# A change to a kernel

A Trainium2 kernel in Tile. Each change is traced through the code before it is run; then its result is given, and at the end why.

## The inputs

The reference program's inputs, by name, type and shape:

~~~text
x: float32 [16, 1024, 256]
adj: int32 [16, 1024, 1024]
L0_gnn_Wq: float32 [256, 256]
L0_gnn_bq: float32 [256]
L0_gnn_Wk: float32 [256, 256]
L0_gnn_bk: float32 [256]
L0_gnn_Wv: float32 [256, 256]
L0_gnn_bv: float32 [256]
L0_gnn_Wo: float32 [256, 256]
L0_gnn_bo: float32 [256]
L1_gnn_a_0: float32 [256, 1]
L1_gnn_a_1: float32 [256, 1]
L1_gnn_a_2: float32 [256, 1]
L1_gnn_a_3: float32 [256, 1]
~~~

## The kernel

This version passes the check below.

~~~python
from contextlib import ExitStack
import concourse.bass as bass
import concourse.tile as tile
from concourse import mybir
from concourse.masks import make_identity
from concourse._compat import with_exitstack
F32 = mybir.dt.float32
F32R = mybir.dt.float32r
BF16 = mybir.dt.bfloat16
I32 = mybir.dt.int32
U16 = mybir.dt.uint16
AF = mybir.ActivationFunctionType
ALU = mybir.AluOpType
AX = mybir.AxisListType
P = 128
HEADS = 8
HD = 32
GROUP = 4
N_KINDS = 4
EPS = 1e-5
SLOPE = 0.2
NEG_INF = -9000000000000000.0
MASKED = -1e30
MIXED = (0, 1, 4, 5)
BY_BLOCKS = {7: (0, 1), 0: (4, 5)}
def by_blocks(t):
    return BY_BLOCKS.get(t, MIXED)
def place_of(h):
    return (h // 2 % 2) * P + (h // 4) * 2 * HD + (h % 2) * HD
FLOOR = 1e28
def by_chunk(place):
    return place.rearrange("p (c n) -> p c n", n=P)
@with_exitstack
def gnn_kernel(
    ctx: ExitStack,
    tc: tile.TileContext,
    x: bass.AP,
    adj: bass.AP,
    wq: bass.AP,
    bq: bass.AP,
    wk: bass.AP,
    bk: bass.AP,
    wv: bass.AP,
    bv: bass.AP,
    wo: bass.AP,
    bo: bass.AP,
    a_0: bass.AP,
    a_1: bass.AP,
    a_2: bass.AP,
    a_3: bass.AP,
    out: bass.AP,
):
    nc = tc.nc
    B, N, D = x.shape
    NT = N // P
    NC = D // P
    SCALE = HD ** (-0.5)
    HALF = 512
    NB = P // HD
    LAG = NT + 1
    LEAD = NT + 1
    KEY_STEPS = (6, 9, 10, 13, 16, 20, 22, 24)
    KEPT = LAG + 1
    const = ctx.enter_context(tc.tile_pool(name="const", bufs=1))
    graph = ctx.enter_context(tc.tile_pool(name="graph", bufs=2))
    keys = ctx.enter_context(tc.tile_pool(name="keys", bufs=1))
    work = ctx.enter_context(tc.tile_pool(name="work", bufs=2))
    ptp = ctx.enter_context(tc.tile_pool(name="ptp", bufs=7))
    dram = ctx.enter_context(tc.tile_pool(name="dram", bufs=2, space=bass.MemoryType.DRAM))
    small = ctx.enter_context(tc.tile_pool(name="small", bufs=4))
    ps_s = ctx.enter_context(tc.tile_pool(name="ps_s", bufs=1, space=bass.MemoryType.PSUM))
    ps_tr = ctx.enter_context(tc.tile_pool(name="ps_tr", bufs=2, space=bass.MemoryType.PSUM))
    ps_acc = ctx.enter_context(tc.tile_pool(name="ps_acc", bufs=2, space=bass.MemoryType.PSUM))
    banks = [ps_acc.tile([P, 2, D], F32, tag=f"acc{i}", name=f"acc{i}", bufs=1) for i in range(2)]
    sums_place, brief, early, late = (banks[i // 2][:, i % 2, :] for i in range(4))
    sides = [ps_s.tile([P, N], F32, tag=f"s{i}", name=f"s{i}") for i in range(2)]
    ident = const.tile([P, P], F32, name="ident")
    make_identity(nc, ident)
    less_half = const.tile([P, 1], F32, name="less_half")
    nc.vector.memset(less_half, -0.5)
    bq_t = const.tile([P, NC], F32, name="bq_t")
    bk_t = const.tile([P, NC], F32, name="bk_t")
    a_t = const.tile([P, NC, N_KINDS], F32, name="a_t")
    bv_t = const.tile([P, D], F32, name="bv_t")
    bo_t = const.tile([P, D], F32, name="bo_t")
    def load_biases():
        with nc.allow_non_contiguous_dma(reason="a few hundred elements, once"):
            nc.sync.dma_start(out=bq_t, in_=bq.rearrange("(c p) -> p c", p=P))
            nc.sync.dma_start(out=bk_t, in_=bk.rearrange("(c p) -> p c", p=P))
            for k, a in enumerate((a_0, a_1, a_2, a_3)):
                nc.sync.dma_start(out=a_t[:, :, k], in_=a.rearrange("(c p) o -> p (c o)", p=P))
        for i in range(2):
            nc.sync.dma_start(
                out=bv_t[:, i * P : (i + 1) * P].rearrange("p (r d) -> p r d", r=2),
                in_=bv.rearrange("(r i d) -> i r d", i=2, r=2)[i].partition_broadcast(P),
            )
        nc.sync.dma_start(out=bo_t, in_=bo.partition_broadcast(P))
    weight_rows = {}
    def load_weights():
        for w, name in ((wq, "wqT"), (wk, "wkT"), (wv, "wvT"), (wo, "woT")):
            weight_rows[name] = work.tile([P, NC, D], F32, tag="p", name=f"{name}_rows", bufs=4)
            nc.sync.dma_start(out=weight_rows[name], in_=w.rearrange("(c p) f -> p c f", p=P))
    def transposed_weight(name, copy=nc.vector.tensor_copy):
        rows = weight_rows[name]
        wt = const.tile([P, NC, D], F32, name=name)
        tr = ps_tr.tile([P, 4, P], F32, tag="tr", name=f"{name}_tr")
        for fc in range(NC):
            for oc in range(NC):
                nc.tensor.transpose(tr[:, fc * NC + oc, :], rows[:, oc, fc * P : (fc + 1) * P], ident)
        if name == "wvT":
            for fc in range(NC):
                nc.vector.tensor_copy(
                    wt[:, fc].rearrange("p (i r d) -> p r i d", i=2, r=2),
                    tr[:, fc * NC : (fc + 1) * NC].rearrange("p r (i d) -> p r i d", i=2),
                )
        else:
            copy(wt.rearrange("p c f -> p (c f)"), tr.rearrange("p c f -> p (c f)"))
        return wt
    def norm_of(mv):
        g = nc.gpsimd
        n = mv.shape[1]
        def place(name, dtype=F32):
            if n <= 4:
                return small.tile([P, 4], dtype, tag=name, name=name)[:, :n]
            places.append(name)
            return many[:, len(places) * n - n : len(places) * n].bitcast(dtype)
        places = []
        if n > 4:
            many = work.tile([P, D], F32, tag="wide", name="many", bufs=1)
        ve = place("ve")
        g.tensor_scalar(ve, mv[:, :, 1], EPS, None, ALU.add)
        r = place("r")
        g.tensor_tensor(r, ve, less_half.to_broadcast([P, n]), ALU.pow)
        shift = place("shift")
        g.tensor_tensor(shift, mv[:, :, 0], r, ALU.mult)
        g.tensor_scalar(shift, shift, -1.0, None, ALU.mult)
        return r, shift
    def stats_place(n):
        if n > 4:
            return work.tile([P, n, nc.vector.BN_AGGR_DIM], F32, tag="h0", name="mv", bufs=1)
        return small.tile([P, 4, nc.vector.BN_AGGR_DIM], F32, tag="mv", name="mv")[:, :n, :]
    def stats_of(xt, mv):
        st = small.tile([P, nc.vector.BN_STATS_DIM], F32, tag="bnst")
        nc.vector.bn_stats(out=st, in_=xt)
        nc.vector.bn_aggr(out=mv, in_=st)
    qds, kds, vs, keysets, weights = {}, {}, {}, {}, {}
    class Piece:
        def __init__(self, b, first, n=1):
            self.b, self.first, self.n = b, first, n
            self.cols = slice(first * P, (first + n) * P)
            self.projected, self.halved, self.queries = [], [], []
            self.tags = ("xin", "h0", "hT", "halves", "hTm") if n == 1 else ("pT", "pT", "pT", "p", "blocks")
        def buffer(self, i, shape, dtype=F32):
            tag = self.tags[i]
            if tag == "pT":
                return ptp.tile(shape, dtype, tag=tag, name=tag)
            bufs = {"p": 4, "blocks": 3, "halves": 2 if self.n == 1 else 4, "qt": 2, "xin": 2}.get(tag, 1)
            return work.tile(shape, dtype, tag=tag, name=tag, bufs=bufs)
        def load(self, queue=nc.gpsimd):
            self.x = self.buffer(0, [P, self.n, D])
            queue.dma_start(
                out=self.x, in_=x[self.b, self.cols, :].rearrange("(t p) d -> p t d", p=P)
            )
        def stats(self):
            mv = stats_place(self.n)
            for t in range(self.n):
                stats_of(self.x[:, t, :], mv[:, t, :])
            self.norm = norm_of(mv)
        def normed(self):
            r, shift = self.norm
            self.h = self.buffer(1, [P, self.n, D])
            for t in range(self.n):
                nc.scalar.activation(
                    self.h[:, t, :], self.x[:, t, :], AF.Relu,
                    bias=shift[:, t : t + 1], scale=r[:, t : t + 1],
                )
        def turn(self):
            self.hT = self.buffer(2, [P, NC, self.n * P])
            self.hTm = self.buffer(4, [P, NC, self.n * P])
            for c in range(NC):
                if self.n > 1:
                    tr = ps_tr.tile([P, self.n, P], F32, tag="tr", name="trn0")
                elif c == 0:
                    tr = by_chunk(late)
                for t in range(self.n):
                    nc.tensor.transpose(
                        tr[:, c if self.n == 1 else t, :], self.h[:, t, c * P : (c + 1) * P], ident
                    )
                if self.n > 1:
                    nc.scalar.copy(self.hT[:, c, :], tr.rearrange("p t n -> p (t n)"))
                    nc.vector.tensor_copy(
                        self.hTm[:, c, :].rearrange("p (t k b) -> p t k b", t=self.n, b=NB),
                        tr.rearrange("p t (b k) -> p t k b", b=NB),
                    )
            self.h_ps = tr
        def turned(self):
            nc.scalar.copy(self.hT, self.h_ps)
            nc.scalar.copy(
                self.hTm.rearrange("p c (k b) -> p c k b", b=NB),
                self.h_ps.rearrange("p c (b k) -> p c k b", b=NB),
            )
        def project(self, which, oc):
            wT, bias = ((weights["wkT"], bk_t), (weights["wqT"], bq_t))[which]
            b, w = self.b, self.n * P
            if b not in kds:
                kds[b] = dram.tile([NC, P, 2, N], F32, tag="kd", name=f"kd_{b}")
            if b not in qds and which == 1:
                qds[b] = dram.tile([NT, NC, P, 2, 2, P], F32, tag="qd", name=f"qd_{b}")
            if self.n > 1:
                ps = ps_tr.tile([P, w], F32, tag="tr", name="proj")
            else:
                ps = (brief, early)[which][:, oc * P : (oc + 1) * P]
            for fc in range(NC):
                nc.tensor.matmul(
                    ps,
                    lhsT=wT[:, fc, oc * P : (oc + 1) * P],
                    rhs=(self.hT, self.hTm)[which][:, fc, :],
                    start=(fc == 0),
                    stop=(fc == NC - 1),
                )
            self.projected.append((which, oc, ps, bias))
        def high(self):
            which, oc, ps, bias = self.projected.pop(0)
            halves = self.buffer(3, [P, 2 * self.n * P], F32R)
            order = "p (w t n) -> p w t n" if which == 0 else "p (t w n) -> p w t n"
            parts = halves.rearrange(order, w=2, n=P)
            ps = ps.rearrange("p (t n) -> p t n", n=P)
            nc.scalar.activation(parts[:, 0], ps, AF.Identity, bias=bias[:, oc : oc + 1])
            self.halved.append((which, oc, ps, bias, halves, parts))
        def split(self):
            which, oc, ps, bias, halves, parts = self.halved.pop(0)
            nc.vector.scalar_tensor_tensor(
                parts[:, 1], ps, bias[:, oc : oc + 1], parts[:, 0].bitcast(F32), ALU.add, ALU.subtract
            )
            halves = halves.bitcast(F32)
            if which == 0:
                self.write_keys(oc, halves, nc.sync)
            elif self.n > 1:
                to = qds[self.b][self.first : self.first + self.n, oc]
                for twice in range(2):
                    (nc.sync, nc.scalar)[twice].dma_start(
                        out=to[:, :, twice].rearrange("t p w n -> p t (w n)"),
                        in_=halves.rearrange("p (t x) -> p t x", t=self.n),
                    )
            else:
                self.queries.append((oc, halves))
        def raised(self, which):
            self.full = work.tile([P, NC, P], F32, tag="wide", name="full", bufs=1)
            for _ in range(NC):
                _, oc, ps, bias = self.projected.pop(0)
                nc.scalar.activation(self.full[:, oc], ps, AF.Identity, bias=bias[:, oc : oc + 1])
        def halve(self, which):
            halves = self.buffer(3, [P, NC, 2, P], F32R)
            nc.gpsimd.tensor_copy(halves[:, :, 0], self.full)
            nc.gpsimd.tensor_tensor(halves[:, :, 1], self.full, halves[:, :, 0].bitcast(F32), ALU.subtract)
            places = [(oc, halves[:, oc].bitcast(F32).rearrange("p w n -> p (w n)")) for oc in range(NC)]
            if which == 0:
                for oc, place in places:
                    self.write_keys(oc, place, nc.gpsimd)
            else:
                self.queries = places
        def write_queries(self):
            for oc, halves in self.queries:
                nc.gpsimd.dma_start(
                    out=qds[self.b][self.first, oc].rearrange("p u w n -> p u (w n)"),
                    in_=halves.unsqueeze(1).to_broadcast([P, 2, 2 * P]),
                )
        def write_keys(self, oc, halves, queue):
            queue.dma_start(
                out=kds[self.b][oc, :, :, self.cols],
                in_=halves.rearrange("p (w n) -> p w n", w=2),
            )
        def values(self):
            b = self.b
            if b not in vs:
                vs[b] = graph.tile([P, NT, D], F32, tag="v", name=f"v_{b}")
            for t in range(self.n):
                ps = late if self.n == 1 else ps_tr.tile([P, D], F32, tag="tr", name="vproj")
                self.vproj = ps
                for i, hT in enumerate((self.hTm, self.hT)):
                    for fc in range(NC):
                        nc.tensor.matmul(
                            ps[:, i * P : (i + 1) * P],
                            lhsT=hT[:, fc, t * P : (t + 1) * P],
                            rhs=weights["wvT"][:, fc, i * P : (i + 1) * P],
                            start=(fc == 0),
                            stop=(fc == NC - 1),
                        )
                if self.n > 1:
                    self.biased(t)
        def biased(self, t=0):
            nc.vector.tensor_tensor(vs[self.b][:, self.first + t, :], self.vproj, bv_t, ALU.add)
    def load_key(b, h):
        kt = keys.tile([P, N], F32R, tag=f"k{h}", name=f"k{h}_{b}")
        c, r = divmod(h, GROUP)
        nc.sync.dma_start(
            out=kt.bitcast(F32),
            in_=kds[b][c, r * HD : (r + 1) * HD]
            .rearrange("d w n -> (d w) n").unsqueeze(1).to_broadcast([2 * HD, 2, N]),
        )
        keysets.setdefault(b, {})[h] = kt
    def mixed(rows):
        return rows.rearrange("(b k) n -> k b n", b=NB)
    def in_order(rows):
        return rows.rearrange("(k b) n -> b k n", b=NB)
    def blocks_of(p):
        blocks = work.tile([P, NB, NT, HD], F32, tag="blocks", bufs=3)
        nc.vector.transpose(blocks.rearrange("p b j q -> p j b q"), p)
        return blocks.rearrange("p b j q -> p b (j q)")
    def placed(blocks, pT):
        for a in range(NB):
            nc.sync.dma_start(
                out=pT[:, a * NT * HD : (a + 1) * NT * HD], in_=blocks[a * HD : (a + 1) * HD]
            )
        return pT.rearrange("p (a j q) -> p j a q", a=NB, j=NT)
    h1s, x1ds, masks = {}, {}, {}
    h1T = const.tile([P, NC, N], F32, name="h1T")
    mirror = const.tile([P, NT // 2, NT // 2, P], F32, name="mirror")
    def mirrored(t, first, end):
        half = NT // 2
        if t >= half:
            return [mirror[:, first - t - 1 : end - t - 1, t - half, :]]
        places = []
        for j in range(first, min(end, half)):
            row, at = (half - 1, t) if j == half - 1 else (half - 2, t + j - 1)
            places.append(mirror[:, row, at : at + 1, :])
        if end > half:
            places.append(mirror[:, t, max(first, half) - half : end - half, :])
        return places
    def mirrored_block(t, j):
        return mirrored(t, j, j + 1)[0][:, 0, :]
    kinds_seen = const.tile([P, B * NT], F32, name="kinds_seen")
    class Attend:
        def __init__(self, b, t):
            self.b, self.t = b, t
            self.rows = slice(t * P, (t + 1) * P)
            self.probs, self.turned = {}, {}
            self.second = (1, 3, 5, 7) if b * NT + t < LAG else (4, 6)
        def load_queries(self):
            self.qt = work.tile([P, HEADS, P], F32R, tag="qt")
            q = qds[self.b][self.t].rearrange("c (r d) u w n -> (d u w) (c r) n", d=HD)
            nc.sync.dma_start(out=self.qt.bitcast(F32), in_=q)
        def load(self):
            self.adj = work.tile([P, N], I32, tag="adj", bufs=1)
            (nc.gpsimd if self.b + self.t else nc.sync).dma_start(
                out=self.adj, in_=mixed(adj[self.b, self.rows, :])
            )
        def load_nodes(self):
            self.xb = work.tile([P, D], F32, tag="xb", bufs=1)
            nc.gpsimd.dma_start(out=self.xb, in_=mixed(x[self.b, self.rows, :]))
        def mask(self):
            nc.gpsimd.tensor_scalar(self.neg, self.adj, 0.0, MASKED, ALU.is_equal, ALU.mult)
            self.sums = small.tile([P, HEADS], F32, tag="sums")
        def add_bias(self):
            nc.gpsimd.tensor_tensor(self.xb, self.xb, bo_t, ALU.add)
        def flag(self):
            i = self.b * NT + self.t
            self.neg = work.tile([P, N], BF16, tag="neg", bufs=KEPT)
            masks[self.b, self.t] = self.neg
            nc.scalar.activation(
                self.neg, self.adj, AF.Square, bias=less_half, accum_out=kinds_seen[:, i : i + 1]
            )
        def scores(self, h):
            self.ps = sides[h in self.second]
            for nh in range(N // HALF):
                cols = slice(nh * HALF, (nh + 1) * HALF)
                nc.tensor.matmul(
                    self.ps[:, cols],
                    lhsT=self.qt[:, h, :],
                    rhs=keysets[self.b][h][:, cols],
                    start=True,
                    stop=True,
                )
        def softmax_max(self, h):
            p = work.tile([P, N], F32, tag="p", bufs=4)
            nmx = small.tile([P, 1], F32, tag="nmx")
            nc.vector.tensor_tensor_reduce(
                out=p, in0=sides[h in self.second], in1=self.neg, scale=-SCALE, scalar=FLOOR,
                op0=ALU.add, op1=ALU.min, accum_out=nmx,
            )
            self.probs[h] = (p, nmx)
        def softmax_exp(self, h):
            p, nmx = self.probs[h]
            to, of = p, p
            if (h in MIXED) != (h in by_blocks(self.t)):
                was = p
                p = work.tile([P, N], F32, tag="p", bufs=4)
                orders = "p (j q b) -> p j b q", "p (j b q) -> p j b q"
                if h not in MIXED:
                    orders = "p (j b q) -> p j q b", "p (j q b) -> p j q b"
                to, of = (a.rearrange(order, b=NB, q=HD) for a, order in zip((p, was), orders))
                self.probs[h] = p, nmx
            nc.scalar.activation(to, of, AF.Exp, bias=nmx, scale=-1.0, accum_out=self.sums[:, h : h + 1])
        def turn(self, h, half):
            if half == 0:
                self.turned[h] = ptp.tile([P, NT, P], F32, tag="pT", name="pT")
            copy = nc.vector.tensor_copy if h in MIXED else nc.scalar.copy
            turn_half(self.probs[h][0], self.turned[h], half, copy)
        def turn_blocks(self, h):
            self.blocks = blocks_of(self.probs[h][0])
        def place_blocks(self, h):
            self.turned[h] = placed(self.blocks, ptp.tile([P, N], F32, tag="pT", name="pT"))
        def reciprocals(self):
            rec = small.tile([P, HEADS], F32, tag="rec")
            nc.vector.tensor_scalar(rec, self.sums, 1e-30, None, ALU.max)
            nc.vector.reciprocal(rec, rec)
            self.wide = work.tile([P, HEADS, HD], F32, tag="wide", bufs=1)
            nc.gpsimd.tensor_copy(self.wide, rec.unsqueeze(2).to_broadcast([P, HEADS, HD]))
        def turn_reciprocals(self):
            self.rec_ps = by_chunk(brief)
            for g in range(NC):
                heads = self.wide[:, g * GROUP : (g + 1) * GROUP, :]
                nc.tensor.transpose(self.rec_ps[:, g, :], heads.rearrange("p g d -> p (g d)"), ident)
        def turned_reciprocals(self):
            self.recT = work.tile([P, NC, P], F32, tag="x1b", bufs=1)
            nc.scalar.copy(self.recT, self.rec_ps)
        def combine(self, g):
            for j in range(NT):
                for r in range(GROUP):
                    h = g * GROUP + r
                    nc.tensor.matmul(
                        sums_place[r * HD : (r + 1) * HD, g * P : (g + 1) * P],
                        lhsT=vs[self.b][:, j, place_of(h) : place_of(h) + HD],
                        rhs=self.turned[h][:, j],
                        start=(j == 0),
                        stop=(j == NT - 1),
                    )
        def combined(self):
            self.oT = work.tile([P, NC, P], F32, tag="h0", bufs=1)
            nc.vector.tensor_tensor(self.oT, by_chunk(sums_place), self.recT, ALU.mult)
        def output(self):
            self.y = brief
            for g in range(NC):
                nc.tensor.matmul(
                    self.y, lhsT=self.oT[:, g, :], rhs=weights["woT"][:, g, :], start=(g == 0), stop=(g == NC - 1)
                )
        def residual(self):
            self.x1 = work.tile([P, D], F32, tag="x1", bufs=1)
            nc.vector.tensor_tensor(self.x1, self.y, self.xb, ALU.add)
        def keep(self):
            if self.t == 0:
                x1ds[self.b] = dram.tile([N, D], F32, tag=f"x1d{self.b}", name=f"x1d_{self.b}", bufs=1)
            nc.sync.dma_start(out=x1ds[self.b][self.rows, :], in_=self.x1)
        def normed(self):
            if self.t == 0:
                h1s[self.b] = graph.tile([P, NT, D], F32, tag="h1", name=f"h1_{self.b}")
            r, shift = self.norm
            nc.scalar.activation(
                h1s[self.b][:, self.t, :], self.x1, AF.Relu, bias=shift[:, 0:1], scale=r[:, 0:1]
            )
        def turn_normed(self):
            tr = by_chunk(brief)
            for c in range(NC):
                nc.tensor.transpose(tr[:, c, :], h1s[self.b][:, self.t, c * P : (c + 1) * P], ident)
            self.h1_ps = tr
        def turned_normed(self):
            nc.scalar.copy(
                h1T[:, :, self.rows].rearrange("p c (b k) -> p c b k", b=NB),
                self.h1_ps.rearrange("p c (k b) -> p c b k", b=NB),
            )
    def norms(tile_0, piece):
        both = [(a, x) for a, x in ((tile_0, tile_0 and tile_0.x1), (piece, piece and piece.x[:, 0, :])) if a]
        if both:
            mv = stats_place(len(both))
            for i, (_, xt) in enumerate(both):
                stats_of(xt, mv[:, i, :])
            r, shift = norm_of(mv)
            for i, (a, _) in enumerate(both):
                a.norm = r[:, i : i + 1], shift[:, i : i + 1]
    def turn_half(p, pT, half, copy=nc.scalar.copy):
        tr = ps_tr.tile([P, 4, P], F32, tag="tr", name="trp")
        for j in range(4):
            jj = half * 4 + j
            nc.tensor.transpose(tr[:, j, :], p[:, jj * P : (jj + 1) * P], ident)
        copy(pT[:, half * 4 : half * 4 + 4, :], tr)
    class Edges:
        def __init__(self, b, t, last=False):
            self.b, self.t, self.last = b, t, last
            self.rows = slice(t * P, (t + 1) * P)
            self.side = sides[t % 2 if last else 1]
            self.tags = {"sel": ("p", 4), "pT1": ("pT", 7)} if last else {}
            if last and t % 2:
                self.tags |= {"ha": ("hT", 1), "x1b": ("x1", 1), "h0": ("xb", 1)}
            self.sums = (late if t % 2 else sums_place) if last else early
        def buffer(self, tag, shape):
            tag, bufs = self.tags.get(tag, (tag, 1))
            return (ptp if tag in ("pT", "pT1") else work).tile(shape, F32, tag=tag, name=tag, bufs=bufs)
        def prepare(self):
            self.ha = self.buffer("ha", [P, NC, P])
            for c in range(NC):
                nc.gpsimd.tensor_scalar(
                    self.ha[:, c].rearrange("p (k b) -> p k b", b=NB),
                    h1T[:, c, self.rows].rearrange("p (b k) -> p k b", b=NB),
                    a_t[:, c, 0:1], 0.0, ALU.mult, ALU.add,
                )
        def score(self, nh):
            first, end = nh * NT // 2, (nh + 1) * NT // 2
            for j in range(first, min(end, self.t)):
                block = self.side[:, j * P : (j + 1) * P]
                nc.tensor.transpose(
                    block.rearrange("p (b k) -> p k b", b=NB), mirrored_block(j, self.t), ident
                )
            cols = slice(max(first, self.t) * P, end * P)
            if self.t < end:
                for c in range(NC):
                    nc.tensor.matmul(
                        self.side[:, cols],
                        lhsT=self.ha[:, c, :],
                        rhs=h1T[:, c, cols],
                        start=(c == 0),
                        stop=(c == NC - 1),
                    )
        def keep(self, nh):
            first, end = max(nh * NT // 2, self.t + 1), (nh + 1) * NT // 2
            for place in mirrored(self.t, first, end) if first < end else ():
                width = place.shape[1]
                blocks = self.side[:, first * P : (first + width) * P]
                nc.scalar.copy(
                    place.rearrange("p j (k b) -> p j k b", b=NB),
                    blocks.rearrange("p (j b k) -> p j k b", b=NB, k=HD),
                )
                first += width
        def softmax_max(self):
            self.sel = self.buffer("sel", [P, N])
            self.top = small.tile([P, 1], F32, tag="top")
            nc.vector.tensor_tensor_reduce(
                out=self.sel, in0=self.side, in1=masks[self.b, self.t], scale=-SLOPE, scalar=3e38,
                op0=ALU.add, op1=ALU.min, accum_out=self.top,
            )
        def bend(self):
            if not self.last:
                self.less = work.tile([P, N], F32, tag="less", name="less", bufs=1)
                nc.scalar.activation(self.less, self.sel, AF.Relu, scale=1 - 1 / SLOPE)
        def leak(self):
            self.nmx = small.tile([P, 1], F32, tag="nmx1")
            if self.last:
                for to, y in ((self.nmx, self.top), (self.sel, self.sel)):
                    nc.vector.scalar_tensor_tensor(to, y, 1 / SLOPE, y, ALU.mult, ALU.min)
            else:
                less = small.tile([P, 1], F32, tag="less1")
                nc.gpsimd.tensor_scalar(less, self.top, 0.0, 1 / SLOPE - 1, ALU.min, ALU.mult)
                nc.gpsimd.tensor_tensor(self.nmx, self.top, less, ALU.add)
                nc.gpsimd.tensor_tensor(self.sel, self.sel, self.less, ALU.subtract)
        def softmax_exp(self):
            self.total = small.tile([P, 1], F32, tag="total")
            nc.scalar.activation(
                self.sel, self.sel, AF.Exp, bias=self.nmx, scale=-1.0, accum_out=self.total
            )
        def load_nodes(self):
            self.x1 = self.buffer("x1b", [P, D])
            nc.gpsimd.dma_start(out=self.x1, in_=x1ds[self.b][self.rows, :])
        def turn_blocks(self):
            self.blocks = blocks_of(self.sel)
        def place_blocks(self):
            self.pT = placed(self.blocks, self.buffer("pT1", [P, N]))
        def gather(self, half):
            for j in range(half * NT // 2, (half + 1) * NT // 2):
                for a in range(NB):
                    nc.tensor.matmul(
                        self.sums[a * HD : (a + 1) * HD, :], lhsT=self.pT[:, j, a], rhs=h1s[self.b][:, j, :],
                        start=(j == 0), stop=(j == NT - 1),
                    )
        def store(self):
            rec = small.tile([P, 1], F32, tag="rec1")
            nc.vector.reciprocal(rec, self.total)
            ot = self.buffer("h0", [P, D])
            nc.vector.scalar_tensor_tensor(ot, self.sums, rec, self.x1, ALU.mult, ALU.add)
            nc.sync.dma_start(out=mixed(out[self.b, self.rows, :]), in_=ot)
    def layer_1_of_kinds(b):
        h1 = graph.tile([P, NT, D], F32, tag="h1", name=f"h1g_{b}")
        for t in range(NT):
            rows = slice(t * P, (t + 1) * P)
            xt = work.tile([P, D], F32, tag="x1", bufs=1)
            nc.sync.dma_start(out=xt, in_=in_order(x1ds[b][rows, :]))
            mv = stats_place(1)
            stats_of(xt, mv[:, 0, :])
            r, shift = norm_of(mv)
            nc.scalar.activation(h1[:, t, :], xt, AF.Relu, bias=shift[:, 0:1], scale=r[:, 0:1])
            tr = by_chunk((early, brief)[t % 2])
            for c in range(NC):
                nc.tensor.transpose(tr[:, c, :], h1[:, t, c * P : (c + 1) * P], ident)
            nc.scalar.copy(h1T[:, :, rows], tr)
        for t in range(NT):
            rows = slice(t * P, (t + 1) * P)
            at = work.tile([P, N], I32, tag="adj", bufs=1)
            nc.sync.dma_start(out=at, in_=adj[b, rows, :])
            xt = work.tile([P, D], F32, tag="x1b", bufs=1)
            nc.sync.dma_start(out=xt, in_=in_order(x1ds[b][rows, :]))
            code = work.tile([P, N], BF16, tag="neg", bufs=KEPT)
            nc.gpsimd.tensor_scalar(code, at, 5.0, 0.0, ALU.min, ALU.max)
            sel = work.tile([P, N], F32, tag="sel", bufs=1)
            nc.vector.memset(sel, NEG_INF)
            for k in range(N_KINDS):
                ha = work.tile([P, NC, P], F32, tag="ha", bufs=1)
                for c in range(NC):
                    nc.gpsimd.tensor_scalar(
                        ha[:, c], h1T[:, c, rows], a_t[:, c, k : k + 1], 0.0, ALU.mult, ALU.add
                    )
                is_k = work.tile([P, N], U16, tag="neg", bufs=KEPT)
                nc.vector.tensor_scalar(is_k, code, float(k + 1), None, ALU.is_equal)
                e = sides[k % 2]
                for nh in range(N // HALF):
                    cols = slice(nh * HALF, (nh + 1) * HALF)
                    for c in range(NC):
                        nc.tensor.matmul(
                            e[:, cols], lhsT=ha[:, c, :], rhs=h1T[:, c, cols],
                            start=(c == 0), stop=(c == NC - 1),
                        )
                nc.vector.copy_predicated(sel, is_k, e)
            nc.vector.scalar_tensor_tensor(sel, sel, SLOPE, sel, ALU.mult, ALU.max)
            nmx = small.tile([P, 1], F32, tag="nmx1")
            nc.vector.tensor_reduce(nmx, sel, AX.X, ALU.max, negate=True)
            total = small.tile([P, 1], F32, tag="total")
            nc.scalar.activation(sel, sel, AF.Exp, bias=nmx, scale=1.0, accum_out=total)
            pT = ptp.tile([P, NT, P], F32, tag="pT1", name="pT1g", bufs=1)
            for half in range(2):
                turn_half(sel, pT, half)
            o = late
            for j in range(NT):
                nc.tensor.matmul(o, lhsT=pT[:, j, :], rhs=h1[:, j, :], start=(j == 0), stop=(j == NT - 1))
            rec = small.tile([P, 1], F32, tag="rec1")
            nc.vector.reciprocal(rec, total)
            ot = work.tile([P, D], F32, tag="h0", bufs=1)
            nc.vector.scalar_tensor_tensor(ot, o, rec, xt, ALU.mult, ALU.add)
            nc.sync.dma_start(out=out[b, rows, :], in_=ot)
    def attend_of(s):
        return Attend(*divmod(s, NT)) if 0 <= s < B * NT else None
    def edges_of(s):
        s -= LAG
        return Edges(*divmod(s, NT), s >= (B - 1) * NT) if 0 <= s < B * NT else None
    def piece_of(s):
        s += LEAD
        return Piece(*divmod(s, NT)) if s < B * NT else None
    with tc.manual_schedule():
        first = [Piece(0, 0, 4), Piece(0, 4, 4)]
        piece_was, piece_next = Piece(1, 0), piece_of(0)
        now, nxt = attend_of(0), attend_of(1)
        for piece in first:
            piece.load(nc.sync)
        load_weights()
        piece_was.load(nc.sync)
        now.load()
        load_biases()
        piece_next.load(nc.sync)
        for piece in first:
            piece.stats()
        for name in ("wqT", "wkT"):
            weights[name] = transposed_weight(name, nc.scalar.copy)
        def projected(piece, which):
            for oc in range(NC):
                piece.project(which, oc)
                piece.high()
                piece.split()
        first[0].normed()
        first[0].turn()
        first[1].normed()
        projected(first[0], 1)
        for name in ("wvT", "woT"):
            weights[name] = transposed_weight(name)
        first[1].turn()
        projected(first[0], 0)
        now.load_queries()
        projected(first[1], 0)
        for h in range(4):
            load_key(0, h)
        projected(first[1], 1)
        for h in range(4, HEADS):
            load_key(0, h)
        piece_was.stats()
        piece_was.normed()
        now.flag()
        now.mask()
        nxt.load()
        first[0].values()
        piece, edge, edge_was = piece_next, None, None
        piece.stats()
        piece_was.turn()
        piece_was.turned()
        for oc in range(NC):
            piece_was.project(0, oc)
        piece_was.raised(0)
        gone = was = None
        for s in range(B * NT + 1):
            b, t = divmod(s, NT)
            def load_keys(h, end):
                if t == NT - 1 and b + 1 < B and 2 * h + end in KEY_STEPS:
                    load_key(b + 1, KEY_STEPS.index(2 * h + end))
                if t == 0 and 0 < b < B and 2 * (HEADS + h) + end in KEY_STEPS:
                    load_key(b, KEY_STEPS.index(2 * (HEADS + h) + end))
            nxt2, edge_nxt, piece_nxt = attend_of(s + 2), edges_of(s + 1), piece_of(s + 1)
            for h in range(HEADS):
                ending, eh = (now, h - 1) if h >= 1 else (was, HEADS - 1)
                turning, th = (now, h - 2) if h >= 2 else (was, HEADS + h - 2)
                load_keys(h, 0)
                if now:
                    now.scores(h)
                if h == 0 and piece_was:
                    piece_was.halve(0)
                if s == 0 and h == 1:
                    first[1].values()
                if h == 3 and edge:
                    edge.softmax_max()
                if now:
                    now.softmax_max(h)
                if h == 5:
                    if was:
                        was.residual()
                    norms(was, piece_nxt)
                if h == 1 and edge:
                    edge.keep(0)
                if h == 2 and gone:
                    gone.turned_normed()
                if ending:
                    ending.softmax_exp(eh)
                if h == 3 and was:
                    was.turned_reciprocals()
                if h == 3 and edge:
                    edge.bend()
                    edge.keep(1)
                if h == 3:
                    if was:
                        was.combine(1)
                    if piece_was:
                        piece_was.biased()
                    if was:
                        was.combined()
                if h == 5 and piece:
                    piece.turn()
                    piece.turned()
                if turning and th in by_blocks(turning.t):
                    turning.turn_blocks(th)
                    turning.place_blocks(th)
                elif turning:
                    turning.turn(th, 0)
                    turning.turn(th, 1)
                if h == 0:
                    if edge:
                        edge.score(0)
                    if gone:
                        gone.normed()
                    if edge_was:
                        edge_was.turn_blocks()
                        edge_was.place_blocks()
                if h == 1:
                    if gone:
                        gone.turn_normed()
                    if piece_was:
                        piece_was.project(1, 0)
                        piece_was.project(1, 1)
                    if was:
                        was.reciprocals()
                    if piece_nxt:
                        piece_nxt.load()
                if h == 2:
                    if edge:
                        edge.score(1)
                    if piece_was:
                        piece_was.values()
                    if was:
                        was.turn_reciprocals()
                        was.add_bias()
                if h == 3:
                    if nxt:
                        nxt.load_queries()
                    if edge:
                        edge.leak()
                    if edge_was:
                        edge_was.load_nodes()
                    if nxt:
                        nxt.flag()
                        nxt.mask()
                if h == 4:
                    if was:
                        was.output()
                    if piece_was:
                        piece_was.raised(1)
                        piece_was.halve(1)
                    if piece:
                        piece.normed()
                    if piece_was:
                        piece_was.write_queries()
                    if edge_nxt:
                        edge_nxt.prepare()
                    if nxt2:
                        nxt2.load()
                if h == 6:
                    if edge:
                        edge.softmax_exp()
                    if was:
                        was.keep()
                    if now:
                        now.load_nodes()
                if h == 7:
                    if piece:
                        piece.project(0, 0)
                        piece.project(0, 1)
                    if edge_was:
                        edge_was.gather(0)
                        edge_was.gather(1)
                        edge_was.store()
                    if piece:
                        piece.raised(0)
                    if now:
                        now.combine(0)
                load_keys(h, 1)
            gone, was, now, nxt = was, now, nxt, nxt2
            edge_was, edge = edge, edge_nxt
            piece_was, piece = piece, piece_nxt
        gone.normed()
        gone.turn_normed()
        gone.turned_normed()
        tiles = [edge_was, edge] + [edges_of(B * NT + LAG - NT + t) for t in range(1, NT)]
        for i in range(1, len(tiles) + 2):
            edge = tiles[i] if i < len(tiles) else None
            if edge:
                edge.score(0)
                edge.score(1)
            if i <= len(tiles):
                tiles[i - 1].turn_blocks()
                tiles[i - 1].place_blocks()
            if i >= 3:
                tiles[i - 3].store()
            if i >= 2:
                tiles[i - 2].load_nodes()
            if edge:
                edge.keep(0)
                edge.keep(1)
                edge.softmax_max()
                edge.bend()
                edge.leak()
                edge.softmax_exp()
            if i + 1 < len(tiles):
                tiles[i + 1].prepare()
            if i >= 2:
                tiles[i - 2].gather(0)
                tiles[i - 2].gather(1)
        tiles[-1].store()
        seen = small.tile([P, B], F32, tag="seen", bufs=1)
        nc.vector.tensor_reduce(seen, kinds_seen.rearrange("p (b t) -> p b t", t=NT), AX.X, ALU.max)
        turned = ps_tr.tile([B, P], F32, tag="tr", name="seenT")
        nc.tensor.transpose(turned, seen, ident)
        most = small.tile([B, 1], F32, tag="most", bufs=1)
        nc.vector.tensor_reduce(most, turned, AX.X, ALU.max)
        row = ps_tr.tile([1, B], F32, tag="tr", name="row")
        nc.tensor.transpose(row, most, ident[:B, :B])
        top = small.tile([1, B + 1], F32, tag="tops", bufs=1)
        nc.vector.tensor_copy(top[:, :B], row)
        nc.vector.tensor_reduce(top[:, B : B + 1], top[:, :B], AX.X, ALU.max)
        other = small.tile([1, B + 1], I32, tag="other", bufs=1)
        nc.vector.tensor_scalar(other, top, N / 4 + 1.0, None, ALU.is_gt)
    def found(i):
        return nc.values_load(
            other[0:1, i : i + 1], min_val=0, max_val=1,
            skip_runtime_bounds_check_because="the result of a comparison is 0 or 1",
        )
    with tc.If(found(B) > 0):
        for b in range(B):
            with tc.If(found(b) > 0):
                layer_1_of_kinds(b)
_INS = [
    "x", "adj",
    "L0_gnn_Wq", "L0_gnn_bq", "L0_gnn_Wk", "L0_gnn_bk", "L0_gnn_Wv", "L0_gnn_bv", "L0_gnn_Wo", "L0_gnn_bo",
    "L1_gnn_a_0", "L1_gnn_a_1", "L1_gnn_a_2", "L1_gnn_a_3",
]
def kernel(**inputs):
    import numpy as np
    import concourse.bacc as bacc
    from concourse.bass_utils import run_bass_kernel_spmd
    nc = bacc.Bacc("TRN2", target_bir_lowering=False, num_devices=1)
    arrays, args = {}, []
    for name in _INS:
        a = np.ascontiguousarray(inputs[name])
        arrays[f"in_{name}"] = a
        args.append(nc.dram_tensor(f"in_{name}", a.shape, mybir.dt.from_np(a.dtype), kind="ExternalInput").ap())
    shape = inputs["x"].shape
    args.append(nc.dram_tensor("out_0", shape, F32, kind="ExternalOutput").ap())
    with tile.TileContext(nc) as tc:
        gnn_kernel(tc, *args)
    r = run_bass_kernel_spmd(nc, [arrays], core_ids=[0])
    return r.results[0]["out_0"]
~~~

## The check

Each version is built for the chip and then run in the instruction-level simulator with its race detector on. The run must end, and the outputs must be finite and agree with the reference within bounds. A version can fail by a data race, a semaphore race, a deadlock, NaN or inf, wrong values, a read of memory that it has not written, or a refusal by the build. The simulator fills memory that was never written with NaN and refuses most reads of bytes that still belong to an earlier tile. Tile gives a tile its slot at its first write; tiles of one tag take their slots in the order in which the code first writes them, while other ready work may be reordered; a deadlock over slots is found when the kernel is built. The race detector takes semaphore waits and drains, with what follows from them, as order. Queue order serves between TensorE's matmuls and transposes, except in the row-tile case below; on another engine it does not order a compute instruction's write after an earlier compute instruction's read, whatever the distance. It also counts as data races, when nothing orders them, two engines on one PSUM bank and 32-partition quadrant, reads included; two matmuls from different row tiles of one tiling mode into one bank and quadrant; and two Pool instructions in which different Q7 cores both read or both write the same 16 partitions, the cores being counted from each operand's start partition. A wait on an engine's compute instruction covers its earlier compute instructions. Most reads of SBUF or PSUM bytes last written under another tensor's name are refused, padding included.

## Change 1, to the kernel above

~~~diff
--- before.py
+++ after.py
@@ -181,7 +181,7 @@
                 if self.n > 1:
                     tr = ps_tr.tile([P, self.n, P], F32, tag="tr", name="trn0")
                 elif c == 0:
-                    tr = by_chunk(late)
+                    tr = ps_tr.tile([P, 4, P], F32, tag="tr", name="trh")[:, :NC]
                 for t in range(self.n):
                     nc.tensor.transpose(
                         tr[:, c if self.n == 1 else t, :], self.h[:, t, c * P : (c + 1) * P], ident
@@ -426,7 +426,7 @@
                         stop=(j == NT - 1),
                     )
         def combined(self):
-            self.oT = work.tile([P, NC, P], F32, tag="h0", bufs=1)
+            self.oT = self.recT
             nc.vector.tensor_tensor(self.oT, by_chunk(sums_place), self.recT, ALU.mult)
         def output(self):
             self.y = brief
@@ -700,12 +700,12 @@
                     first[1].values()
                 if h == 3 and edge:
                     edge.softmax_max()
-                if now:
-                    now.softmax_max(h)
-                if h == 5:
+                if h == 6:
                     if was:
                         was.residual()
                     norms(was, piece_nxt)
+                if now:
+                    now.softmax_max(h)
                 if h == 1 and edge:
                     edge.keep(0)
                 if h == 2 and gone:
@@ -714,16 +714,13 @@
                     ending.softmax_exp(eh)
                 if h == 3 and was:
                     was.turned_reciprocals()
+                if h == 3 and piece_was:
+                    piece_was.raised(1)
                 if h == 3 and edge:
                     edge.bend()
                     edge.keep(1)
-                if h == 3:
-                    if was:
-                        was.combine(1)
-                    if piece_was:
-                        piece_was.biased()
-                    if was:
-                        was.combined()
+                if h == 3 and t and piece_was:
+                    piece_was.biased()
                 if h == 5 and piece:
                     piece.turn()
                     piece.turned()
@@ -764,17 +761,20 @@
                         nxt.load_queries()
                     if edge:
                         edge.leak()
-                    if edge_was:
-                        edge_was.load_nodes()
+                    if piece_was:
+                        piece_was.halve(1)
                     if nxt:
                         nxt.flag()
                         nxt.mask()
                 if h == 4:
                     if was:
-                        was.output()
-                    if piece_was:
-                        piece_was.raised(1)
-                        piece_was.halve(1)
+                        was.combine(1)
+                    if not t and piece_was:
+                        piece_was.biased()
+                    if was:
+                        was.combined()
+                    if edge_was:
+                        edge_was.gather(0)
                     if piece:
                         piece.normed()
                     if piece_was:
@@ -783,7 +783,16 @@
                         edge_nxt.prepare()
                     if nxt2:
                         nxt2.load()
+                if h == 5:
+                    if was:
+                        was.output()
+                    if edge_was:
+                        edge_was.load_nodes()
                 if h == 6:
+                    if piece:
+                        piece.project(0, 0)
+                        piece.project(0, 1)
+                        piece.raised(0)
                     if edge:
                         edge.softmax_exp()
                     if was:
@@ -791,15 +800,9 @@
                     if now:
                         now.load_nodes()
                 if h == 7:
-                    if piece:
-                        piece.project(0, 0)
-                        piece.project(0, 1)
                     if edge_was:
-                        edge_was.gather(0)
                         edge_was.gather(1)
                         edge_was.store()
-                    if piece:
-                        piece.raised(0)
                     if now:
                         now.combine(0)
                 load_keys(h, 1)
~~~

### Trace

1. Diff, in order.
- `turn`, n==1: transposes go to a `tr`-tagged PSUM tile, `[:, :NC]`, instead of `late`.
- `combined`: `oT` is now `recT` (tag `x1b`, bufs 1), not a new `h0` tile.
- `residual`/`norms`: from h=5 to h=6, ahead of `softmax_max(6)`.
- `raised(1)`: from h=4 to h=3 (reads `early`, writes tag `wide`).
- `combine(1)` and `combined`: h=3 to h=4. `biased`: h=3 if t, else h=4 after `combine(1)`.
- `halve(1)`: h=4 to h=3 (tag `halves`).
- `gather(0)`: h=7 to h=4, after `combined`. `gather(1)` stays at h=7.
- `output` to h=5, then `load_nodes` of `edge_was` (from h=3).
- `project(0,·)` and `raised(0)` to h=6 (`brief`, `wide`).

2. PSUM map. `sides` take 4 banks, `tr` 2, `acc0` and `acc1` one each. `acc0` holds `sums_place` and `brief`; `acc1` holds `early` and `late`. The new tile `[P, 4, P]` F32 is 2 KiB, equal to the largest of the other `tr` tiles, so no bank is added. `tr[:, c, :]` with c=0,1 writes both chunks, and `turned` reads exactly `[P, 2, P]` through two ScalarE copies at once after `turn`. The next `tr` tile comes from `turning.turn` in the same h, after both copies in code order. Two slots suffice.

3. Does splitting `gather` break its accumulation? j=0 starts at h=4, j=4..7 run at h=7 with start=False. The Trainium skill's PSUM page says a `first_mm` matmul clears the written bits over its whole bank and quadrants, so any start into `acc1` between would lose the j=0..3 sum.
- PE work after `gather(0)`: h=5 scores (`sides`), `piece.turn` (`tr`), head turning (`tr`), `output` (`brief`, `acc0`).
- h=6: scores, turning, `project(0,·)`. `(brief, early)[0]` is `brief`, `acc0`.
- h=7: scores, turning, then `gather(1)`.
Nothing touches `acc1`. `project(1,·)` into `early` is at h=1 and `values` into `late` at h=2, both earlier. The old `turn` into `late` at h=5 would have cleared the bits; it is moved away. Could `edge_was` be a `last` edge with sums in `sums_place`? At s=B*NT its index is B*NT-10, below (B-1)*NT=B*NT-8. It always uses `early`.

4. Is `early`'s projection read before `gather(0)` overwrites it? `raised(1)` at h=3 pops the two h=1 entries; `gather(0)` is at h=4. `biased` reads `late` at h=3, or at h=4 before `gather(0)`. ScalarE reading `early` and VectorE reading `late` share `acc1`, one tile object, so Tile's bank tracking orders the pair. Closed.

5. `brief`: h=1 `turn_normed`, h=2 `turned_normed` then `turn_reciprocals`, h=3 `turned_reciprocals`, h=5 `output`, h=6 `residual` and then `project(0,·)`, `raised(0)`. Every read precedes the next write. For `sums_place`, `now.combine(0)` of step s-1 fills columns 0..127 at h=7, starts into `brief` clear bits only, and `combine(1)` fills 128..255 at h=4 with its own start at j=0. `combined` reads both before `now.combine(0)` at h=7. The group of `combine` is contiguous in the code.

6. Slots of `pT`, bufs=7, with `combine(1)` later. Middle step: was heads 0..3 are released by the previous h=7. Heads 6 and 7 of was are turned at h=0 and h=1, now heads 0, 1, 2 at h=2, 3, 4. The h=4 turning precedes `combine(1)`. Live then: was 4,5,6,7 and now 0,1,2, seven in total. Seven allocations before now 2 is was 3, already released. So the last slot is just available. At h=7, now 0..5 are six live. At s=0 `first[1].hT` is last read by `values` at h=1, before head 0 is turned at h=2. Last step s=B*NT: now is None and only heads 4..7 live. `pT1` for non-last edges is a separate tag, held from h=0 to h=7 and renewed at the next h=0. No cycle.

7. `vs`, tag `v`, bufs=2. At t=0 `piece_was` is (b+1, 0), whose `biased` is the first write of `v_{b+1}`, taking the slot of `v_{b-1}`. The last read of that is `was.combine(1)` with was=(b-1, 7), now at h=4. Had `biased` stayed at h=3, the write would wait on a later instruction. The guard `not t` puts it after `combine(1)`; the tile() call in `values` takes no slot. For t=1..7 the tile already exists, so h=3 is harmless. `t` is the loop's divmod value and nothing rebinds it.

8. `x1b`, bufs 1: `recT` written h=3, rewritten in place at h=4, read by `output` at h=5, then `load_nodes` follows `output` in the code, and `store` reads x1 at h=7. The next `recT` is at the following h=3. In place: `tensor_tensor` takes one PSUM and one SBUF input, output pattern identical to in1, so each element is read before its own write. The name is unchanged, so the foreign-bytes check has nothing to refuse.

9. `wide`, bufs 1: `self.wide` h=1, read by transposes h=2; `full` of `raised(1)` h=3, read by `halve(1)` h=3; `full` of `raised(0)` h=6, read by `halve(0)` at next h=0, before the next `reciprocals` at h=1. `halves`, 2 slots: `halve(0)` at h=0, `halve(1)` at h=3, `write_queries` at h=4. Both in order. `halve` uses all 128 partitions from partition 0 on Pool, so its core split matches its neighbours.

10. `x1`, bufs 1: the previous one is read by `gone.normed` at h=0, the new one written at h=6, `norms` follows, `keep` is later in h=6. `xb` is read by `residual` at the top of h=6, ahead of `now.load_nodes` there. `piece_nxt.norm` is first used at next h=4, `gone.norm` at next h=0. `hT` from h=5 feeds `project(0)` at h=6. `h0` now alternates h (h=4) and `ot` (h=7), with one user fewer.

11. Weighing. No step leaves an open fault. The riskiest new access is `gather(1)` adding onto `early` three heads after `gather(0)`; it is closed by `tr = ps_tr.tile(...)[:, :NC]` and by `project(0,·)` landing in `brief`. The tightest count is seven live `pT` tiles in seven slots. The forecast is that the version passes.

Verdict before the run: it passes the check (chance of passing: 88 in 100).

### Result

The version passed the check.

## Why change 1 passed

A near version deadlocked:

~~~text
DeadlockException: Deadlock detected!
Tile v_2_2655 (needed by I-2676, InstTensorTensor from kernel.py::292) is waiting for a slot of tag 'v' of pool 'graph' (bufs=2); all of that tag's slots are held by v_0_342, v_1_460.
Tile trp_2708 (needed by I-2709, InstMatmult from kernel.py::474) is waiting for a slot of tag 'tr' of pool 'ps_tr' (bufs=2); all of that tag's slots are held by trp_2678, trp_2684.
If the tiles on a line above must be live at the same time, raise bufs= for their tag or give some of them another tag.
  line 877, in kernel: with tile.TileContext(nc) as tc:
~~~

From that version to this one:

~~~diff
--- before.py
+++ after.py
@@ -182,5 +182,5 @@
                     tr = ps_tr.tile([P, self.n, P], F32, tag="tr", name="trn0")
                 elif c == 0:
-                    tr = by_chunk(late)
+                    tr = ps_tr.tile([P, 4, P], F32, tag="tr", name="trh")[:, :NC]
                 for t in range(self.n):
                     nc.tensor.transpose(
@@ -720,5 +720,5 @@
                     edge.bend()
                     edge.keep(1)
-                if h == 3 and piece_was:
+                if h == 3 and t and piece_was:
                     piece_was.biased()
                 if h == 5 and piece:
@@ -770,4 +770,7 @@
                     if was:
                         was.combine(1)
+                    if not t and piece_was:
+                        piece_was.biased()
+                    if was:
                         was.combined()
                     if edge_was:
~~~

The change moves `was.combine(1)` to h=4. At t=0 the first write of a new `vs` tile is `biased`, and `tag="v"` has two slots (`graph`, bufs=2). At s=8, `piece_was` is piece (2, 0), so `v_2` needs the slot of `v_0`. The last reader of `v_0` is `combine(1)` of `was` = (0, 7).

`if h == 3 and t and piece_was:` skips the early write at t=0, and `if not t and piece_was:` puts it after `was.combine(1)`. For t=1..7 the tile already holds its slot.

In the near version `biased` ran at h=3 for every t. Its message has `v_2_2655` waiting while `v_0_342` and `v_1_460` hold the slots. The second line likely closes the cycle. Head 1 is in `MIXED` and, at t=0, not in `by_blocks`, so at h=3 its two `tr` tiles are copied by VectorE, behind `biased`. They are likely `trp_2678` and `trp_2684`. The next head's `trp_2708` finds no slot, and its transpose stands before `combine(1)` on TensorE, so `v_0` is never released.

The deciding rule comes from the check: a slot is taken at the first write. The message confirms it.

On a chip. No chip run of this version is shown, and a pass in the simulator leaves that open.

The trace in hindsight. The forecast was right. Step 7 decided it: it names `v_{b+1}`, `v_{b-1}`, the last read in `was.combine(1)`, and the `not t` guard, which is exactly the near version's fault. It stops at "the write would wait on a later instruction" and does not follow the queue through the `tr` slots. The pass settles, in the simulator, the doubt over `gather` split between h=4 and h=7 and, at the build, the one over seven live `pT` tiles in seven slots. Step 4 leaned on Tile's tracking for the ScalarE and VectorE reads of one bank; the pass raised no race there.

To carry over. When a tile's last read moves later under a manual schedule, compare it with the first write of the tile that takes its slot, at the iteration where a new one begins. Then check whether that first write blocks copies whose PSUM slots the last reader's queue needs.
